# A change to a kernel

A Trainium2 kernel in Tile for eight cores. Each change is traced through the code before it is run; then its result is given, and at the end why.

## The inputs

From the reference program:

~~~python
kernel_name = 'mk_prb_d1_jaxref_r4_a3a1dd'
~~~

The reference program's inputs, by name, type and shape, before any split over the cores:

~~~text
L0_attn_x: bfloat16 [2, 2048, 256]
L0_attn_Wqk_t: bfloat16 [256, 256]
L0_attn_Wv_t: bfloat16 [256, 256]
L0_attn_Wo_t: bfloat16 [256, 256]
L0_attn_tau_t: bfloat16 [16, 1, 1]
L0_attn_Wqk_c: bfloat16 [256, 256]
L0_attn_Wv_c: bfloat16 [256, 256]
L0_attn_Wo_c: bfloat16 [256, 256]
L0_attn_tau_c: bfloat16 [8, 1, 1]
L0_attn_ln1_w: bfloat16 [256]
L0_attn_ln1_b: bfloat16 [256]
L0_attn_ln2_w: bfloat16 [256]
L0_attn_ln2_b: bfloat16 [256]
L0_attn_gamma1: bfloat16 [256]
L0_attn_gamma2: bfloat16 [256]
L0_ffn_router_W: bfloat16 [256, 8]
L0_ffn_router_b: bfloat16 [8]
L0_ffn_W1: bfloat16 [8, 256, 1024]
L0_ffn_b1: bfloat16 [8, 1024]
L0_ffn_W2: bfloat16 [8, 1024, 256]
L0_ffn_b2: bfloat16 [8, 256]
~~~

## The kernel

This version passes the check below. Parts that the changes do not touch are left out, as marked.

~~~python
import concourse.bass as bass
import concourse.tile as tile
from concourse import mybir
from concourse.libnrt import logical_to_physical_core_id
from concourse.masks import make_identity
from concourse.kernels.custom_comms.operand import get_peer_info
dt = mybir.dt
BF, F32 = dt.bfloat16, dt.float32
A = mybir.AluOpType
AF = mybir.ActivationFunctionType
AX = mybir.AxisListType
EPS = 1e-5
ALL = [list(range(8))]
def input_shard_spec():
    head4 = ("core_b", "hbm")
    return {
        "L0_attn_x": ("core_a", None, None),
        "L0_attn_Wqk_t": (None, head4),
        "L0_attn_Wv_t": (None, head4),
        "L0_attn_tau_t": (head4, None, None),
    }
def kernel(tc, ins, outs):
    nc = tc.nc
    V, S, G, PE, SY = nc.vector, nc.scalar, nc.gpsimd, nc.tensor, nc.sync
    out = outs[0]
    x = ins["L0_attn_x"]
    from contextlib import ExitStack
    es = ExitStack()
    with es:
        cst = es.enter_context(tc.sbuf_pool(name="cst", bufs=1))
        wk = es.enter_context(tc.sbuf_pool(name="wk", bufs=2))
        ep = es.enter_context(tc.sbuf_pool(name="ep", bufs=7))
        wpl = es.enter_context(tc.sbuf_pool(name="wpl", bufs=6))
        dr = es.enter_context(tc.tile_pool(name="dram", bufs=1, space=bass.MemoryType.DRAM))
        sp_ = es.enter_context(tc.psum_pool(name="sps", bufs=3))
        op_ = es.enter_context(tc.psum_pool(name="ops", bufs=1))
        mp_ = es.enter_context(tc.psum_pool(name="mps", bufs=1))
        def chip(arm):
            rank = arm.logical % 8
            return rank, [type(arm.pa).from_phys(logical_to_physical_core_id(arm.logical - rank + r, arm.node_id_4),
                                                 node_id=arm.node_id_4) for r in range(8)]
        def ct(shape, dtype, name):
            return cst.tile(shape, dtype, name=name)
        wide = [True]
        def misc():
            if wide[0]:
                return sp_.tile([128, 1024], F32, name="sm", tag="s")[:, 0:512]
            return mp_.tile([128, 512], F32, name="misc", tag="misc")[:]
        def miscb():
            if wide[0]:
                return sp_.tile([128, 2048], BF, name="smb", tag="s")[:, 0:1024]
            return mp_.tile([128, 1024], BF, name="miscb", tag="misc")[:]
        es.enter_context(tc.manual_schedule(engines={mybir.EngineType.PE, mybir.EngineType.Activation}))
        S.preload_act_table_set("natural_log_exp_and_others")
        idf = ct([128, 128], F32, "idf")
        with tc.high_priority(offset=600):
            make_identity(nc, idf[:])
        idb = ct([128, 128], BF, "idb")
        with tc.high_priority(offset=600):
            G.tensor_copy(idb[:], idf[:])
        epst = ct([128, 1], F32, "epst")
        G.memset(epst[:], EPS)
        warm = ct([128, 512], BF, "warm")
        V.memset(warm[:], 0.0)
        pbat = PE.partition_id() // 4
        vp = V.partition_id() // 4
        vbat, vb4 = vp * 4, vp * 512
        xt = [ct([128, 4, 256], BF, f"xt{P}") for P in range(4)]
        xv = x.rearrange("b (P q p) d -> (b P) p q d", P=4, q=4)
        for q in (0, 2):
            SY.dma_start(out=xt[0][:, q:q + 2], in_=xv[0][:, q:q + 2])
        for P in range(1, 4):
            SY.dma_start(out=xt[P][:], in_=xv[P])
        tau4 = ct([128, 4], BF, "tau4")
        S.dma_start(out=tau4[:], in_=ins["L0_attn_tau_t"].rearrange("h a b -> (a b) h").broadcast_to([128, 4]))
        vec = [ct([4, 128], BF, f"vec{i}") for i in range(2)]
        for i, n in enumerate(("ln1_w", "ln1_b")):
            S.dma_start(out=vec[0][2 * i:2 * i + 2], in_=ins["L0_attn_" + n].rearrange("(k p) -> k p", p=128))
        wq = ct([128, 2, 64], BF, "wq")
        S.dma_start(out=wq[:], in_=ins["L0_attn_Wqk_t"].rearrange("(k p) c -> p k c", p=128))
        wv = ct([128, 2, 64], BF, "wv")
        S.dma_start(out=wv[:], in_=ins["L0_attn_Wv_t"].rearrange("(k p) c -> p k c", p=128))
        pid = SY.partition_id()
        xo = ct([128, 4, 256], BF, "xo")
        SY.dma_start(out=xo[:], in_=x.rearrange("b (P q p) d -> (b q) p P d", P=4, q=4)[bass.ds(pid % 4, 1)][0])
        for i, n in enumerate(("ln2_w", "ln2_b")):
            SY.dma_start(out=vec[1][2 * i:2 * i + 2], in_=ins["L0_attn_" + n].rearrange("(k p) -> k p", p=128))
        rw = ct([128, 2, 8], BF, "rw")
        SY.dma_start(out=rw[:], in_=ins["L0_ffn_router_W"].rearrange("(k p) c -> p k c", p=128))
        rb = ct([128, 8], BF, "rb")
        SY.dma_start(out=rb[:], in_=ins["L0_ffn_router_b"].rearrange("(o c) -> o c", o=1).broadcast_to([128, 8]))
        b1r = ct([64, 128], BF, "b1r")
        SY.dma_start(out=b1r[:], in_=ins["L0_ffn_b1"].rearrange("e (f p) -> (e f) p", p=128))
        b2 = ct([8, 256], BF, "b2")
        SY.dma_start(out=b2[:], in_=ins["L0_ffn_b2"][:, :])
        wqc = ct([128, 2, 256], BF, "wqc")
        SY.dma_start(out=wqc[:], in_=ins["L0_attn_Wqk_c"].rearrange("(k p) c -> p k c", p=128))
        wvc = ct([128, 2, 256], BF, "wvc")
        SY.dma_start(out=wvc[:], in_=ins["L0_attn_Wv_c"].rearrange("(k p) c -> p k c", p=128))
        woc = ct([128, 2, 256], BF, "woc")
        SY.dma_start(out=woc[:], in_=ins["L0_attn_Wo_c"].rearrange("(k p) c -> p k c", p=128))
        gam1 = ct([128, 256], BF, "gam1")
        SY.dma_start(out=gam1[:], in_=ins["L0_attn_gamma1"].rearrange("(o c) -> o c", o=1).broadcast_to([128, 256]))
        gam2 = ct([128, 256], BF, "gam2")
        SY.dma_start(out=gam2[:], in_=ins["L0_attn_gamma2"].rearrange("(o c) -> o c", o=1).broadcast_to([128, 256]))
        tauc = ct([128, 2], BF, "tauc")
        tcv = ins["L0_attn_tau_c"].rearrange("(v k) a b -> k (a b) v", k=4)
        for k in range(4):
            SY.dma_start(out=tauc[32 * k:32 * k + 32], in_=tcv[k].broadcast_to([32, 2]), allow_slow_non_contiguous=True)
        wo = ct([128, 4, 256], BF, "wo")
        V.memset(wo[:], 0.0)
        wov = ins["L0_attn_Wo_t"].rearrange("(R h d) c -> h d R c", h=4, d=16)
        for h in range(4):
            SY.dma_start(out=wo[32 * h:32 * h + 16], in_=wov[h])
        def busy(n):
            if not wt:
                wt.append(mp_.tile([128, 512], F32, name="misc", tag="misc"))
            for _ in range(n):
                PE.matmul(wt[0][:], lhsT=warm[:, 0:128], rhs=warm[:], start=True, stop=True)
        wt = []
        wps = misc()
        for _ in range(15):
            PE.matmul(wps, lhsT=warm[:, 0:128], rhs=warm[:], start=True, stop=True)
        def rsq(out_ap, in_ap, bias=0.0):
            t = wk.tile([128, 4], F32, name="rsqt")
            n = in_ap.shape[1]
            S.activation(t[:, 0:n], in_ap, AF.Ln, bias=bias)
            S.activation(out_ap, t[:, 0:n], AF.Exp, scale=-0.5)
        lnv = ct([128, 8], F32, "lnv")
        def vectors(i):
            pv = miscb()
            PE.transpose(pv[:, 0:4], vec[i][:], idb[0:4, 0:4])
            V.tensor_copy(lnv[:, 4 * i:4 * i + 4], pv[:, 0:4])
        with tc.high_priority(offset=300):
            vectors(0)
        def lnc(i, k):
            return lnv[:, 2 * i + k:2 * i + k + 1]
        lb1 = ct([128, 2, 128], BF, "lb1")
        lb2 = ct([128, 2, 128], BF, "lb2")
        vb = ct([128, 64], F32, "vb")
        def vbias():
            pb = misc()
            for k in range(2):
                PE.matmul(pb[:, 0:64], lhsT=lb1[:, k, :], rhs=wv[:, k, :], start=(k == 0), stop=(k == 1))
            V.tensor_copy(vb[:], pb[:, 0:64])
        LT, RT, VA, LR = [], [], [], []
        for P in range(4):
            LR.append(ct([128, 1024], BF, f"LR{P}"))
            LT.append(LR[P][:, 0:512])
            RT.append(LR[P][:, 512:1024])
            VA.append(ct([128, 4, 4, 32], BF, f"VA{P}"))
            with tc.high_priority(offset=500 if P < 1 else 0):
                G.memset(VA[P][:, :, :, 16:32], 1.0)
        Lx = [ct([128, 4, 4, 32], BF, f"Lx{i}") for i in range(2)]
        Rx = [ct([128, 4, 4, 32], BF, f"Rx{i}") for i in range(2)]
        for i in range(2):
            with tc.high_priority(offset=500):
                G.memset(Lx[i][:, :, :, 16:32], 0.0)
                G.memset(Rx[i][:, :, :, 16:32], 0.0)
# ... lines 160 to 162 left out
        def build_wp():
            stau = ct([128, 4], F32, "stau")
            G.tensor_scalar(stau[:], tau4[:], 1e-18, 0.5, op0=A.max, op1=A.mult)
            S.activation(stau[:], stau[:], AF.Ln)
            S.activation(stau[:], stau[:], AF.Exp, scale=0.5)
            for k in range(2):
                V.scalar_tensor_tensor(
                    wp[:, k, 0:64].rearrange("p (h d) -> p h d", d=16),
                    wq[:, k, :].rearrange("p (h d) -> p h d", d=16), lnc(0, k),
                    stau[:].unsqueeze(2).broadcast_to([128, 4, 16]), op0=A.mult, op1=A.mult)
                V.tensor_scalar(wp[:, k, 64:128], wv[:, k, :], lnc(0, k), None, op0=A.mult)
            for k in range(2):
                S.copy(lb1[:, k, :], lnc(1, k).broadcast_to([128, 128]))
        mark = {}
        def prep(P):
            st = wk.tile([128, 4, 6], F32, name="st")
            mv = wk.tile([128, 4, 2], F32, name="mv")
            with ExitStack() as order:
                if P in mark:
                    order.enter_context(tc.issue_after(mark[P]))
                for q in range(4):
                    V.bn_stats(st[:, q, :], xt[P][:, q, :])
                    V.bn_aggr(mv[:, q, :], st[:, q, :])
            sc = wk.tile([128, 4], F32, name="sc")
            V.tensor_scalar(sc[:], mv[:, :, 1], 1.0 + EPS, EPS * EPS + EPS, op0=A.mult, op1=A.add)
            yield -1
            rsq(sc[:], sc[:])
            nm = wk.tile([128, 4], F32, name="nm")
            V.scalar_tensor_tensor(nm[:], mv[:, :, 0], -1.0, sc[:], op0=A.mult, op1=A.mult)
            z = wk.tile([128, 4, 256], BF, name="z")
            for q in range(4):
                zi = (V if P == 0 and q < 3 else G).tensor_scalar(z[:, q, :], xt[P][:, q, :], sc[:, q:q + 1], nm[:, q:q + 1],
                                                  op0=A.mult, op1=A.add)
                if P == 0 and q == 2:
                    mark[1] = zi.ins
            yield -1
            pz = miscb()
            for q in range(4):
                for k in range(2):
                    PE.transpose(pz[:, k * 512 + q * 128:k * 512 + q * 128 + 128], z[:, q, k * 128:k * 128 + 128], idb[:])
            zT = wk.tile([128, 2, 512], BF, name="zT")
            with ExitStack() as order:
                if P == 1:
                    order.enter_context(tc.issue_after(mark[3]))
                zi = V.tensor_copy(zT[:].rearrange("p k t -> p (k t)"), pz)
            if P == 0:
                mark[2] = zi.ins
            yield 1
            pr = misc()
            for q in range(4):
                for k in range(2):
                    PE.matmul(pr[:, q * 128:q * 128 + 128], lhsT=zT[:, k, q * 128:q * 128 + 128], rhs=wp[:, k, :],
                              start=(k == 0), stop=(k == 1))
            prv = pr.rearrange("p (q c h d) -> p q c h d", q=4, c=2, h=4)
            L, R = Lx[P % 2], Rx[P % 2]
            V.tensor_copy(L[:, :, :, 0:16], prv[:, :, 0])
            sq = wk.tile([128, 16, 16], F32, name="sq")
            Lv = L[:].rearrange("p q h d -> p (q h) d")
            Rv = R[:].rearrange("p q h d -> p (q h) d")
            if P < 1:
                S.copy(R[:, :, :, 0:16], prv[:, :, 0])
            else:
                G.tensor_copy(Rv[:, :, 0:16], Lv[:, :, 0:16])
            V.tensor_tensor(sq[:], Lv[:, :, 0:16], Lv[:, :, 0:16], op=A.mult)
            q2 = wk.tile([128, 16], F32, name="q2")
            V.tensor_reduce(q2[:], sq[:], axis=AX.X, op=A.add)
            V.tensor_scalar(Lv[:, :, 16], q2[:], -0.5, None, op0=A.mult)
            V.scalar_tensor_tensor(Lv[:, :, 17], q2[:], -0.5, Lv[:, :, 16], op0=A.mult, op1=A.subtract)
            ri = V.tensor_copy(Rv[:, :, 18:20], Lv[:, :, 16:18])
            with tc.issue_after(ri.ins):
                V.tensor_tensor(VA[P][:, :, :, 0:16], prv[:, :, 1],
                                vb[:].rearrange("p (h d) -> p h d", h=4).unsqueeze(1).broadcast_to([128, 4, 4, 16]), op=A.add)
            yield 2
            pl = miscb()
            for q in range(4):
                PE.transpose(pl[:, q * 128:q * 128 + 128], L[:, q].rearrange("p h d -> p (h d)"), idb[:])
            for q in range(4):
                PE.transpose(pl[:, 512 + q * 128:512 + q * 128 + 128], R[:, q].rearrange("p h d -> p (h d)"), idb[:])
            if P < 1:
                S.copy(LR[P][:, 512:1024], pl[:, 512:1024])
                mark[3] = mark[4] = mark[5] = V.tensor_copy(LR[P][:, 0:512], pl[:, 0:512]).ins
            else:
                V.tensor_copy(LR[P][:], pl)
        qcb = ct([128, 256], F32, "qcb")
        vcb = ct([128, 2], F32, "vcb")
        wqc2 = ct([128, 2, 256], BF, "wqc2")
        wvc2 = ct([128, 2, 256], BF, "wvc2")
        ones = ct([128, 128], F32, "ones")
        i32 = ct([128, 32], F32, "i32")
        tcs = ct([128, 2], F32, "tcs")
        def tailw():
            vectors(1)
            yield 1
            for k in range(2):
                G.tensor_copy(lb2[:, k, :], lnc(3, k).broadcast_to([128, 128]))
            with tc.issue_after(mark[5]):
                for R4 in range(4):
                    V.tensor_mul(wo[:, R4, :], wo[:, R4, :], gam1[:])
            pb2 = misc()
            for k in range(2):
                PE.matmul(pb2[:, 0:256], lhsT=lb2[:, k, :], rhs=wqc[:, k, :], start=(k == 0), stop=(k == 1))
            V.tensor_copy(qcb[:], pb2[:, 0:256])
            yield 1
            pb3 = misc()
            for m in range(2):
                for k in range(2):
                    PE.matmul(pb3[:, m:m + 1], lhsT=wvc[:, k, m * 128:m * 128 + 128], rhs=lb2[:, k, 0:1],
                              start=(k == 0), stop=(k == 1))
            V.tensor_copy(vcb[:], pb3[:, 0:2])
            for k in range(2):
                V.tensor_scalar(wqc2[:, k, :], wqc[:, k, :], lnc(2, k), None, op0=A.mult)
                V.tensor_scalar(wvc2[:, k, :], wvc[:, k, :], lnc(2, k), None, op0=A.mult)
                V.tensor_mul(woc[:, k, :], woc[:, k, :], gam2[:])
            yield 1
            V.tensor_scalar(tcs[:], tauc[:], 2048.0 ** -0.5, None, op0=A.mult)
            V.tensor_copy(i32[0:32, :], idf[0:32, 0:32])
            for k in range(1, 4):
                V.tensor_copy(i32[32 * k:32 * k + 32, :], idf[32 * k:32 * k + 32, 32 * k:32 * k + 32])
            V.memset(ones[:], 0.0)
            for k in range(4):
                V.memset(ones[32 * k:32 * k + 32, 32 * k:32 * k + 32], 1.0)
        snd = [ct([128, 1024], BF, f"snd{i}") for i in range(2)]
        snT = [ct([128, 16, 32], BF, f"snT{i}") for i in range(2)]
        NB, NO, SL = 16, 7, 64
        W1, W2 = ins["L0_ffn_W1"], ins["L0_ffn_W2"]
        xn = ct([128, 4, 256], F32, "xn")
        xnb = ct([128, 4, 256], BF, "xnb")
        xnT = ct([128, 2, 512], F32, "xnT")
# ... lines 291 to 295 left out
        XD = dr.tile([NB * SL, 256], BF, name="XD")
        YD = dr.tile([NB * SL, 256], BF, name="YD")
# ... lines 298 to 300 left out
        YDv = YD[:].rearrange("(n p) d -> n p d", p=128)
        zero_dma = SY.dma_start(out=XDv, in_=zer[:].unsqueeze(1).broadcast_to([128, NB // 2, 256])).ins
        xg = ct([128, NB // 2, 256], BF, "xg")
        xgT = ct([128, NB // 2, 2, 128], BF, "xgT")
# ... lines 305 to 308 left out
        rwf = ct([128, 2, 8], F32, "rwf")
        G.iota(i8[:], pattern=[[1, 8]], base=0, channel_multiplier=0, allow_small_or_imprecise_dtypes=True)
        G.iota(rk[:], pattern=[[-1, 8]], base=8, channel_multiplier=0, allow_small_or_imprecise_dtypes=True)
        G.memset(oneb[:], 1.0)
        G.affine_select(out=triu[:], in_=oneb[:], pattern=[[1, 128]], compare_op=A.is_gt, fill=0.0, base=0, channel_multiplier=-1)
        wtiles = {}
        worder = [(0, n) for n in range(2)]
        for n in range(0, 8 + NO + 2, 2):
            worder += [(1, m) for m in (n - 2, n - 1) if 0 <= m < 8 + NO]
            worder += [(0, m) for m in (n + 2, n + 3) if m < 8 + NO]
        wdone = min(i for i, (_, n) in enumerate(worder) if n >= 8)
        expert = {}
        def wload(which, n):
            w = wpl.tile([128, 2048], BF, name="w%d" % (which + 1), tag="w%d" % (which + 1))
            src = (W1.rearrange("e (k p) f -> e p k f", p=128), W2.rearrange("e (f p) c -> e p f c", p=128))[which]
            if n >= 8 and n not in expert:
                expert[n] = SY.value_load(exi[0:1, n - 8:n - 7], min_val=0, max_val=7)
            w = w[:].rearrange("p (k f) -> p k f", k=src.shape[2])
            SY.dma_start(out=w, in_=src[n] if n < 8 else src[bass.ds(expert[n], 1)][0])
            wtiles[which, n] = w
        def b3(ap):
            return ap.unsqueeze(2).broadcast_to([128, 4, 8])
        def b4(ap):
            return ap.unsqueeze(1).broadcast_to([128, 4, 8])
        gd = ct([128, 4, 8], F32, "gd")
        sel = ct([128, NO, 8], F32, "sel")
        def router():
            st = wk.tile([128, 4, 6], F32, name="st")
            mv = wk.tile([128, 4, 2], F32, name="mv")
            with tc.issue_after(mark[4]):
                for q in range(4):
                    V.bn_stats(st[:, q, :], xo[:, q, :])
                    V.bn_aggr(mv[:, q, :], st[:, q, :])
            so = ct([128, 4], F32, "so")
            V.tensor_scalar(so[:], mv[:, :, 1], EPS, None, op0=A.add)
            V.tensor_copy(rwf[:], rw[:])
            yield -1
            rsq(so[:], so[:])
            nmo = ct([128, 4], F32, "nmo")
            V.scalar_tensor_tensor(nmo[:], mv[:, :, 0], -1.0, so[:], op0=A.mult, op1=A.mult)
            for q in range(4):
                V.tensor_scalar(xn[:, q, :], xo[:, q, :], so[:, q:q + 1], nmo[:, q:q + 1], op0=A.mult, op1=A.add)
            for q in range(4):
                last = G.tensor_copy(xnb[:, q, :], xn[:, q, :]).ins
            with tc.issue_after(last):
                for i in range(2):
                    G.memset(snd[i][:], 0.0)
                    G.memset(snT[i][:], 0.0)
            yield -1
            for k in range(2):
                pt = misc()
                for q in range(4):
                    PE.transpose(pt[:, q * 128:q * 128 + 128], xn[:, q, k * 128:k * 128 + 128], idf[:])
                V.tensor_copy(xnT[:, k, :], pt)
                yield 1
            lg = ct([128, 4, 8], F32, "lg")
            for q0_ in (0, 2):
                plg = misc()
                for q in (q0_, q0_ + 1):
                    for k in range(2):
# ... lines 369 to 372 left out
                if q0_ == 0:
                    yield 1
            mx = ct([128, 4], F32, "mx")
            V.tensor_reduce(mx[:], lg[:], axis=AX.X, op=A.max)
            V.tensor_tensor(lg[:], lg[:], b3(mx[:]), op=A.subtract)
            sc8 = ct([128, 4, 8], F32, "sc8")
            V.scalar_tensor_tensor(sc8[:], lg[:], 0.0, b4(rk[:]), op0=A.is_ge, op1=A.mult)
            V.tensor_reduce(mx[:], sc8[:], axis=AX.X, op=A.max)
            oh = ct([128, 4, 8], F32, "oh")
            V.tensor_tensor(oh[:], sc8[:], b3(mx[:]), op=A.is_equal)
            ohb = ct([128, 4, 8], BF, "ohb")
            V.tensor_copy(ohb[:], oh[:])
            yield 1
            eg = ct([128, 4, 8], F32, "eg")
            S.activation(eg[:], lg[:], AF.Exp)
# ... lines 388 to 444 left out
            for q in range(4):
# ... lines 446 to 449 left out
                tc.add_manual_dep(si, zero_dma.name, sync, reason="rows are cleared first")
                sc_.append(si)
            rb_ = SY.dma_start(out=xg[:], in_=XDv).ins
            for si in sc_:
                tc.add_manual_dep(rb_, si.name, sync, reason="all rows are in place")
# ... lines 455 to 483 left out
        def moe():
# ... lines 485 to 493 left out
            def up(n):
                w1 = wtiles[0, n]
                hTs[n] = wk.tile([128, 8, SL], BF, name="hT", tag="hT", bufs=6)
                ph = misc()
                for f in range(8):
                    for k in range(2):
                        PE.matmul(ph[:, f * SL:f * SL + SL], lhsT=w1[:, k, f * 128:f * 128 + 128],
                                  rhs=xgT[:, n // 2, k, (n % 2) * SL:(n % 2) * SL + SL], start=(k == 0), stop=(k == 1))
                hb = wk.tile([128, 8, SL], BF, name="hb")
                V.tensor_tensor(hb[:], ph.rearrange("p (f t) -> p f t", f=8),
                                b1T[:, n, :].unsqueeze(2).broadcast_to([128, 8, SL]), op=A.add)
                V.tensor_scalar(hTs[n][:], hb[:], 0.0, None, op0=A.max)
            def down(p):
                py = misc()
                ns = [n for n in (2 * p, 2 * p + 1) if n < 8 + NO]
                for f in range(8):
                    for n in ns:
                        j = n % 2
                        PE.matmul(py[SL * j:SL * j + SL, 0:256], lhsT=hTs[n][:, f, :],
                                  rhs=wtiles[1, n][:, f, :], start=(f == 0), stop=(f == 7), tile_position=(0, SL * j))
                ys = wk.tile([128, 256], BF, name="ys", bufs=4)
                w = SL * len(ns)
                V.tensor_copy(ys[0:w, :], py[0:w, 0:256])
                G.dma_start(out=YDv[p][0:w], in_=ys[0:w, :])
# ... lines 518 to 533 left out
        TPAIRS = []
        TS = {pr_: ct([128, 4, 4, 4, 128], BF, "TS%d%d" % pr_) for pr_ in TPAIRS}
        Scur, Ecur, Ocur = {}, {}, {}
        steps = [(P, J) for P in range(4) for J in range(16) if (J // 4, P) not in TPAIRS]
        def emit_S(k, keep_warm=0):
            P, J = steps[k]
            JP, Jq = J // 4, J % 4
            s = [sp_.tile([128, 1024], F32, name="s", tag="s") for _ in range(2)]
            for _ in range(keep_warm):
                PE.matmul(s[0][:, 0:512], lhsT=warm[:, 0:128], rhs=warm[:], start=True, stop=True)
            for h in (2, 0, 3, 1):
                PE.matmul(s[h // 2][:, (h % 2) * 512:(h % 2) * 512 + 512],
                          lhsT=LT[JP][32 * h:32 * h + 32, Jq * 128:Jq * 128 + 128],
                          rhs=RT[P][32 * h:32 * h + 32, :], start=True, stop=True, tile_position=(32 * h, 0))
            Scur[k] = s
        def emit_exp(k):
            e = [ep.tile([128, 1024], BF, name="e", tag="e") for _ in range(2)]
            for i in range(2):
                S.activation(e[i][:], Scur[k][i][:], AF.Exp)
            Ecur[k] = e
        def emit_AV(k):
            P, J = steps[k]
# ... lines 556 to 558 left out
            if first:
                Ocur[P] = op_.tile([128, 512], F32, name="O", tag="O")
            O = Ocur[P]
# ... lines 562 to 575 left out
        def emit_T(k, half):
            P, J = steps[k]
            JP, Jq = J // 4, J % 4
            tp = miscb()
            for h in range(2):
                for b in range(4):
                    PE.transpose(tp[:, (4 * h + b) * 128:(4 * h + b) * 128 + 128],
                                 Ecur[k][half][:, h * 512 + b * 128:h * 512 + b * 128 + 128], idb[:])
            for h in range(2):
                V.tensor_copy(TS[(P, JP)][:, :, 2 * half + h, Jq, :],
                              tp[:, 512 * h:512 * h + 512].rearrange("p (b j) -> p b j", b=4))
        def finish(P, rcs):
            oT = wk.tile([128, 16, 32], F32, name="oT")
            V.transpose(oT[:].rearrange("p n d -> p (n d)"), Ocur[P][:])
            rcp = wk.tile([128, 16], F32, name="rcp")
# ... lines 591 to 611 left out
            x1 = wk.tile([128, 256], F32, name="x1")
            x1s[P] = x1
            V.tensor_tensor(x1[:], px[:, 0:256], xn[:, P, :], op=A.add)
            st = wk.tile([128, 6], F32, name="st2")
            mv = wk.tile([128, 2], F32, name="mv2")
            V.bn_stats(st[:], x1[:])
            V.bn_aggr(mv[:], st[:])
            sc = wk.tile([128, 1], F32, name="sc2")
            yield 2
            rsq(sc[:], mv[:, 1:2], epst[:])
            z2 = wk.tile([128, 256], BF, name="z2")
            V.tensor_scalar(z2[:], x1[:], mv[:, 0:1], sc[:], op0=A.subtract, op1=A.mult)
            if P < 3:
                V.tensor_tensor(base[:, P, :], base[:, P, :], x1[:], op=A.add)
            yield -1
            pt = miscb()
            for k in range(2):
                PE.transpose(pt[:, k * 128:k * 128 + 128], z2[:, k * 128:k * 128 + 128], idb[:])
            z2T = wk.tile([128, 2, 128], BF, name="z2T")
            V.tensor_copy(z2T[:].rearrange("p k t -> p (k t)"), pt[:, 0:256])
            yield 1
            pq = misc()
            for k in range(2):
                PE.matmul(pq[:, 0:256], lhsT=z2T[:, k, :], rhs=wqc2[:, k, :], start=(k == 0), stop=(k == 1))
            qf = wk.tile([128, 256], BF, name="qf")
            V.tensor_tensor(qf[:], pq[:, 0:256], qcb[:], op=A.add)
            def values():
                for m in range(2):
                    for k in range(2):
                        PE.matmul(pq[:, 256 + m * 128:384 + m * 128], lhsT=wvc2[:, k, m * 128:m * 128 + 128], rhs=z2T[:, k, :],
                                  start=(k == 0), stop=(k == 1))
                for m in range(2):
                    V.tensor_scalar(vT[:, m, P * 128:P * 128 + 128], pq[:, 256 + m * 128:384 + m * 128], vcb[:, m:m + 1], None,
                                    op0=A.add)
            if P < 3:
                values()
            yield 1
            pg = misc()
            for m in range(2):
                for k in range(4):
                    c0 = m * 128 + 32 * k
                    PE.matmul(pg[32 * k:32 * k + 32, m * 32:m * 32 + 32], lhsT=qf[:, c0:c0 + 32], rhs=qf[:, c0:c0 + 32],
                              start=True, stop=True, tile_position=(0, 32 * k))
            gi = V.tensor_tensor(gacc[:], gacc[:], pg[:, 0:64], op=A.add)
            last_gram.append(gi.ins)
            if P == 3:
                values()
                busy(9)
        last_gram, x1s = [], {}
        lanes = []
        def add(prio, g, ready, isprep=False, npe=0):
            lanes.append([prio, ready, g, isprep, npe])
            lanes.sort(key=lambda t: t[0])
        def stage(ln, k):
            try:
                if ln[0] <= 5:
                    with tc.high_priority(offset=40):
                        d = next(ln[2])
                else:
                    d = next(ln[2])
                ln[1] = k + abs(d)
                return d
            except StopIteration:
                lanes.remove(ln)
                return 0
        def advance(k, force=False):
            for ln in list(lanes):
                if ln[4] and ln[1] <= k:
                    ln[4] -= 1
                    stage(ln, k)
                    break
            for ln in list(lanes):
                if not ln[4] and (ln[1] <= k or (force and ln[3])):
                    if stage(ln, k) >= 0:
                        return
        p0, p1 = prep(0), prep(1)
        def first(g):
            with tc.high_priority(offset=400):
                next(g, None)
        first(p0)
        first(p0)
        with tc.high_priority(offset=300):
            build_wp()
        next(p1)
        first(p0)
        with tc.high_priority(offset=300):
            vbias()
        next(p1)
# ... lines 700 to 703 left out
        next(p1)
        wt.clear()
        for which, n in worder[:wdone]:
            wload(which, n)
        wide[0] = False
        add(1, p1, 0, True)
        add(2, prep(2), 0, True, 2)
        add(3, prep(3), 1, True, 2)
        add(5, router(), 3, npe=2)
        add(6, tailw(), 9)
        moe_added = False
        emit_S(0)
        NS = len(steps)
        for k in range(NS):
            P, J = steps[k]
            emit_exp(k)
            if k + 1 < NS:
                need = max(steps[k + 1][0], steps[k + 1][1] // 4)
                while any(0 < l[0] <= need and l[3] for l in lanes):
                    advance(k, force=True)
                emit_S(k + 1)
            advance(k)
            if k >= NS - 4 and not lanes:
                busy(3)
            emit_AV(k)
            if not moe_added and not any(l[0] == 5 for l in lanes) and k > 6:
                add(6, router_b(), k + 1)
                add(7, moe(), max(k, 23))
                moe_added = True
            while k == NS - 1 and any(l[0] > 5 for l in lanes):
                advance(k + 64)
            if k == NS - 1 or steps[k + 1][0] != P:
                add(-1, finish(P, None), k)
        wide[0] = True
        k = NS
        while lanes:
            advance(k)
            k += 1
        with tc.issue_after(last_gram[-1]):
            V.tensor_tensor(base[:, 3, :], base[:, 3, :], x1s[3][:], op=A.add)
        gr = ct([128, 8, 64], F32, "gr")
        with tc.collective(replica_groups=ALL, shared_outs=[gr[:]], sems=1) as cc:
            (sem,) = cc.sems
            cc.remote_dma_broadcast_einops(gr[:], gacc[:], remote_sem=sem, repeat="R p f -> S p R f")
            cc.wait_inc(sem, 16, acquire=[gr[:]])
        Gm = ct([128, 64], F32, "Gm")
        V.tensor_reduce(Gm[:], gr[:, bass.ds(vbat, 4), :].rearrange("p r f -> p f r"), axis=AX.X, op=A.add)
        Gd = ct([128, 2, 32], F32, "Gd")
        V.tensor_tensor(Gd[:], Gm[:].rearrange("p (g d) -> p g d", d=32), i32[:].unsqueeze(1).broadcast_to([128, 2, 32]), op=A.mult)
        pqd = misc()
        PE.matmul(pqd[:, 0:64], lhsT=ones[:], rhs=Gd[:].rearrange("p g d -> p (g d)"), start=True, stop=True)
        busy(8)
        u = ct([128, 2, 32], F32, "u")
        V.scalar_tensor_tensor(u[:].rearrange("p g d -> p (g d)"), Gm[:], -2.0, pqd[:, 0:64], op0=A.mult, op1=A.add)
        V.tensor_tensor(u[:], u[:], tcs[:].unsqueeze(2).broadcast_to([128, 2, 32]), op=A.mult)
        um = ct([128, 2], F32, "um")
        V.tensor_reduce(um[:], u[:], axis=AX.X, op=A.min)
        us = ct([128, 2], F32, "us")
        for m in range(2):
            S.activation(u[:, m, :], u[:, m, :], AF.Exp, bias=um[:, m:m + 1], scale=-1.0, accum_out=us[:, m:m + 1])
        ur = ct([128, 2], F32, "ur")
        V.reciprocal(ur[:], us[:])
        ab = ct([128, 2, 32], BF, "ab")
        V.tensor_tensor(ab[:], u[:], ur[:].unsqueeze(2).broadcast_to([128, 2, 32]), op=A.mult)
        T = ct([128, 2, 256], BF, "T")
        for m in range(2):
            pT = misc()
            for k in range(4):
                sl = slice(32 * k, 32 * k + 32)
                PE.matmul(pT[sl, 0:256], lhsT=ab[sl, m, :], rhs=woc[sl, m, :],
                          start=True, stop=True, tile_position=(32 * k, 32 * k))
            if m:
                S.copy(T[:, m, :], pT[:, 0:256])
            else:
                V.tensor_copy(T[:, m, :], pT[:, 0:256])
        fin = ct([128, 4, 256], BF, "fin")
        for P in range(4):
            pf = misc()
            for m in range(2):
                PE.matmul(pf[:, 0:256], lhsT=vT[:, m, P * 128:P * 128 + 128], rhs=T[:, m, :], start=(m == 0), stop=(m == 1))
            V.tensor_tensor(fin[:, P, :], pf[:, 0:256], base[:, P, :], op=A.add)
        with tc.collective(replica_groups=ALL, shared_outs=[t[:] for t in fr], sems=4) as cc:
            for arm in tc.SwitchCoreId([mybir.EngineType.Pool]):
                rank, pas = chip(arm)
                peer = get_peer_info(arm.pa, pas[0])
                for P in range(4):
                    cc.remote_dma(fr[P][:, rank, :], fin[:, P, :], remote_sem=cc.sems[P],
                                  pid=peer.peer_pid, routing_id=peer.peer_routing_id, dma_engine_mask=peer.peer_dma_mask)
                if rank == 0:
                    total = sum(bin(get_peer_info(pa, pas[0]).peer_dma_mask).count("1") for pa in pas)
                    for P in range(4):
                        cc.wait_inc(cc.sems[P], total, acquire=[fr[P][:]])
        ov = out.rearrange("b (P q p) d -> P b p q d", P=4, q=4)
        for P in range(4):
            for b in range(2):
                (SY if b else S).dma_start(out=ov[P, b], in_=fr[P][:, 4 * b:4 * b + 4])
~~~

## The check

Each version is built for the chip and then run in the instruction-level simulator with its race detector on. The run must end, and the outputs must be finite and agree with the reference within bounds. A version can fail by a data race, a semaphore race, a deadlock, NaN or inf, wrong values, a read of memory that it has not written, or a refusal by the build. The simulator fills memory that was never written with NaN and refuses most reads of bytes that still belong to an earlier tile. Tile gives a tile its slot at its first write; tiles of one tag take their slots in the order in which the code first writes them, while other ready work may be reordered; a deadlock over slots is found when the kernel is built.

## Change 1, to the kernel above

~~~diff
--- before.py
+++ after.py
@@ -59,14 +59,17 @@
         with tc.high_priority(offset=600):
             G.tensor_copy(idb[:], idf[:])
         epst = ct([128, 1], F32, "epst")
-        G.memset(epst[:], EPS)
+        eps2 = ct([128, 1], F32, "eps2")
+        with tc.high_priority(offset=600):
+            G.memset(epst[:], EPS)
+            G.memset(eps2[:], EPS * EPS + EPS)
         warm = ct([128, 512], BF, "warm")
         V.memset(warm[:], 0.0)
         pbat = PE.partition_id() // 4
         vp = V.partition_id() // 4
         vbat, vb4 = vp * 4, vp * 512
         xt = [ct([128, 4, 256], BF, f"xt{P}") for P in range(4)]
-        xv = x.rearrange("b (P q p) d -> (b P) p q d", P=4, q=4)
+        xv = x.rearrange("b (P p q) d -> (b P) p q d", P=4, q=4)
         for q in (0, 2):
             SY.dma_start(out=xt[0][:, q:q + 2], in_=xv[0][:, q:q + 2])
         for P in range(1, 4):
@@ -82,7 +85,7 @@
         S.dma_start(out=wv[:], in_=ins["L0_attn_Wv_t"].rearrange("(k p) c -> p k c", p=128))
         pid = SY.partition_id()
         xo = ct([128, 4, 256], BF, "xo")
-        SY.dma_start(out=xo[:], in_=x.rearrange("b (P q p) d -> (b q) p P d", P=4, q=4)[bass.ds(pid % 4, 1)][0])
+        SY.dma_start(out=xo[:], in_=x.rearrange("b (P p q) d -> (b q) p P d", P=4, q=4)[bass.ds(pid % 4, 1)][0])
         for i, n in enumerate(("ln2_w", "ln2_b")):
             SY.dma_start(out=vec[1][2 * i:2 * i + 2], in_=ins["L0_attn_" + n].rearrange("(k p) -> k p", p=128))
         rw = ct([128, 2, 8], BF, "rw")
@@ -121,11 +124,16 @@
         wps = misc()
         for _ in range(15):
             PE.matmul(wps, lhsT=warm[:, 0:128], rhs=warm[:], start=True, stop=True)
-        def rsq(out_ap, in_ap, bias=0.0):
+        def rsq(out_ap, in_ap, bias, scale=1.0):
             t = wk.tile([128, 4], F32, name="rsqt")
             n = in_ap.shape[1]
-            S.activation(t[:, 0:n], in_ap, AF.Ln, bias=bias)
+            S.activation(t[:, 0:n], in_ap, AF.Ln, bias=bias, scale=scale)
             S.activation(out_ap, t[:, 0:n], AF.Exp, scale=-0.5)
+        def moments(mv, xx):
+            st = wk.tile([128, 4, 6], F32, name="st")
+            for q in range(4):
+                V.bn_stats(st[:, q, :], xx[:, q, :])
+                V.bn_aggr(mv[:, q, :], st[:, q, :])
         lnv = ct([128, 8], F32, "lnv")
         def vectors(i):
             pv = miscb()
@@ -174,39 +182,49 @@
             for k in range(2):
                 S.copy(lb1[:, k, :], lnc(1, k).broadcast_to([128, 128]))
         mark = {}
+        mvg = ct([128, 3, 4, 2], F32, "mvg")
+        scg = ct([128, 3, 4], F32, "scg")
+        def group():
+            with tc.issue_after(mark[3]):
+                for i, xx in enumerate((xt[2], xt[3], xo)):
+                    moments(mvg[:, i], xx)
+            yield -2
+            lv = wk.tile([128, 3, 4], F32, name="lv")
+            S.activation(lv[:, 0:2, :], mvg[:, 0:2, :, 1], AF.Ln, bias=eps2[:], scale=1.0 + EPS)
+            S.activation(lv[:, 2, :], mvg[:, 2, :, 1], AF.Ln, bias=epst[:])
+            S.activation(scg[:], lv[:], AF.Exp, scale=-0.5)
         def prep(P):
-            st = wk.tile([128, 4, 6], F32, name="st")
-            mv = wk.tile([128, 4, 2], F32, name="mv")
-            with ExitStack() as order:
-                if P in mark:
-                    order.enter_context(tc.issue_after(mark[P]))
-                for q in range(4):
-                    V.bn_stats(st[:, q, :], xt[P][:, q, :])
-                    V.bn_aggr(mv[:, q, :], st[:, q, :])
-            sc = wk.tile([128, 4], F32, name="sc")
-            V.tensor_scalar(sc[:], mv[:, :, 1], 1.0 + EPS, EPS * EPS + EPS, op0=A.mult, op1=A.add)
-            yield -1
-            rsq(sc[:], sc[:])
-            nm = wk.tile([128, 4], F32, name="nm")
-            V.scalar_tensor_tensor(nm[:], mv[:, :, 0], -1.0, sc[:], op0=A.mult, op1=A.mult)
+            if P < 2:
+                mv = wk.tile([128, 4, 2], F32, name="mv")
+                with ExitStack() as order:
+                    if P in mark:
+                        order.enter_context(tc.issue_after(mark[P]))
+                    moments(mv, xt[P])
+                yield -1
+                sc = wk.tile([128, 4], F32, name="sc")
+                rsq(sc[:], mv[:, :, 1], eps2[:], 1.0 + EPS)
+            else:
+                mv, sc = mvg[:, P - 2], scg[:, P - 2, :]
             z = wk.tile([128, 4, 256], BF, name="z")
             for q in range(4):
-                zi = (V if P == 0 and q < 3 else G).tensor_scalar(z[:, q, :], xt[P][:, q, :], sc[:, q:q + 1], nm[:, q:q + 1],
-                                                  op0=A.mult, op1=A.add)
+                zi = (V if q < (3, 0, 2, 0)[P] else G).tensor_scalar(z[:, q, :], xt[P][:, q, :], mv[:, q, 0:1], sc[:, q:q + 1],
+                                                                     op0=A.subtract, op1=A.mult)
                 if P == 0 and q == 2:
                     mark[1] = zi.ins
             yield -1
-            pz = miscb()
-            for q in range(4):
-                for k in range(2):
-                    PE.transpose(pz[:, k * 512 + q * 128:k * 512 + q * 128 + 128], z[:, q, k * 128:k * 128 + 128], idb[:])
             zT = wk.tile([128, 2, 512], BF, name="zT")
+            pz, kb = (sp_.tile([128, 2048], BF, name="smb", tag="s")[:], 1024) if P == 0 else (miscb(), 512)
+            for k in range(2):
+                for q in range(4):
+                    PE.transpose(pz[:, k * kb + q * 128:k * kb + q * 128 + 128], z[:, q, k * 128:k * 128 + 128], idb[:])
             with ExitStack() as order:
                 if P == 1:
                     order.enter_context(tc.issue_after(mark[3]))
-                zi = V.tensor_copy(zT[:].rearrange("p k t -> p (k t)"), pz)
-            if P == 0:
-                mark[2] = zi.ins
+                if P == 0:
+                    V.tensor_copy(zT[:, 0, :], pz[:, 0:512])
+                    S.copy(zT[:, 1, :], pz[:, kb:kb + 512])
+                else:
+                    V.tensor_copy(zT[:].rearrange("p k t -> p (k t)"), pz)
             yield 1
             pr = misc()
             for q in range(4):
@@ -229,18 +247,20 @@
             V.tensor_scalar(Lv[:, :, 16], q2[:], -0.5, None, op0=A.mult)
             V.scalar_tensor_tensor(Lv[:, :, 17], q2[:], -0.5, Lv[:, :, 16], op0=A.mult, op1=A.subtract)
             ri = V.tensor_copy(Rv[:, :, 18:20], Lv[:, :, 16:18])
-            with tc.issue_after(ri.ins):
+            with ExitStack() as order:
+                if P < 1:
+                    order.enter_context(tc.issue_after(ri.ins))
                 V.tensor_tensor(VA[P][:, :, :, 0:16], prv[:, :, 1],
                                 vb[:].rearrange("p (h d) -> p h d", h=4).unsqueeze(1).broadcast_to([128, 4, 4, 16]), op=A.add)
             yield 2
-            pl = miscb()
+            pl, kb = (sp_.tile([128, 2048], BF, name="smb", tag="s")[:], 1024) if P == 0 else (miscb(), 512)
             for q in range(4):
                 PE.transpose(pl[:, q * 128:q * 128 + 128], L[:, q].rearrange("p h d -> p (h d)"), idb[:])
             for q in range(4):
-                PE.transpose(pl[:, 512 + q * 128:512 + q * 128 + 128], R[:, q].rearrange("p h d -> p (h d)"), idb[:])
+                PE.transpose(pl[:, kb + q * 128:kb + q * 128 + 128], R[:, q].rearrange("p h d -> p (h d)"), idb[:])
             if P < 1:
-                S.copy(LR[P][:, 512:1024], pl[:, 512:1024])
-                mark[3] = mark[4] = mark[5] = V.tensor_copy(LR[P][:, 0:512], pl[:, 0:512]).ins
+                S.copy(LR[P][:, 0:512], pl[:, 0:512])
+                mark[3] = V.tensor_copy(LR[P][:, 512:1024], pl[:, kb:kb + 512]).ins
             else:
                 V.tensor_copy(LR[P][:], pl)
         qcb = ct([128, 256], F32, "qcb")
@@ -255,7 +275,7 @@
             yield 1
             for k in range(2):
                 G.tensor_copy(lb2[:, k, :], lnc(3, k).broadcast_to([128, 128]))
-            with tc.issue_after(mark[5]):
+            with tc.issue_after(mark[3]):
                 for R4 in range(4):
                     V.tensor_mul(wo[:, R4, :], wo[:, R4, :], gam1[:])
             pb2 = misc()
@@ -269,18 +289,20 @@
                     PE.matmul(pb3[:, m:m + 1], lhsT=wvc[:, k, m * 128:m * 128 + 128], rhs=lb2[:, k, 0:1],
                               start=(k == 0), stop=(k == 1))
             V.tensor_copy(vcb[:], pb3[:, 0:2])
-            for k in range(2):
-                V.tensor_scalar(wqc2[:, k, :], wqc[:, k, :], lnc(2, k), None, op0=A.mult)
-                V.tensor_scalar(wvc2[:, k, :], wvc[:, k, :], lnc(2, k), None, op0=A.mult)
-                V.tensor_mul(woc[:, k, :], woc[:, k, :], gam2[:])
-            yield 1
-            V.tensor_scalar(tcs[:], tauc[:], 2048.0 ** -0.5, None, op0=A.mult)
-            V.tensor_copy(i32[0:32, :], idf[0:32, 0:32])
-            for k in range(1, 4):
-                V.tensor_copy(i32[32 * k:32 * k + 32, :], idf[32 * k:32 * k + 32, 32 * k:32 * k + 32])
-            V.memset(ones[:], 0.0)
-            for k in range(4):
-                V.memset(ones[32 * k:32 * k + 32, 32 * k:32 * k + 32], 1.0)
+            with tc.issue_after(mark[3]):
+                for k in range(2):
+                    V.tensor_scalar(wqc2[:, k, :], wqc[:, k, :], lnc(2, k), None, op0=A.mult)
+                    V.tensor_scalar(wvc2[:, k, :], wvc[:, k, :], lnc(2, k), None, op0=A.mult)
+                    V.tensor_mul(woc[:, k, :], woc[:, k, :], gam2[:])
+            yield 1
+            with tc.issue_after(mark[3]):
+                V.tensor_scalar(tcs[:], tauc[:], 2048.0 ** -0.5, None, op0=A.mult)
+                V.tensor_copy(i32[0:32, :], idf[0:32, 0:32])
+                for k in range(1, 4):
+                    V.tensor_copy(i32[32 * k:32 * k + 32, :], idf[32 * k:32 * k + 32, 32 * k:32 * k + 32])
+                V.memset(ones[:], 0.0)
+                for k in range(4):
+                    V.memset(ones[32 * k:32 * k + 32, 32 * k:32 * k + 32], 1.0)
         snd = [ct([128, 1024], BF, f"snd{i}") for i in range(2)]
         snT = [ct([128, 16, 32], BF, f"snT{i}") for i in range(2)]
         NB, NO, SL = 16, 7, 64
@@ -333,21 +355,9 @@
         gd = ct([128, 4, 8], F32, "gd")
         sel = ct([128, NO, 8], F32, "sel")
         def router():
-            st = wk.tile([128, 4, 6], F32, name="st")
-            mv = wk.tile([128, 4, 2], F32, name="mv")
-            with tc.issue_after(mark[4]):
-                for q in range(4):
-                    V.bn_stats(st[:, q, :], xo[:, q, :])
-                    V.bn_aggr(mv[:, q, :], st[:, q, :])
-            so = ct([128, 4], F32, "so")
-            V.tensor_scalar(so[:], mv[:, :, 1], EPS, None, op0=A.add)
             V.tensor_copy(rwf[:], rw[:])
-            yield -1
-            rsq(so[:], so[:])
-            nmo = ct([128, 4], F32, "nmo")
-            V.scalar_tensor_tensor(nmo[:], mv[:, :, 0], -1.0, so[:], op0=A.mult, op1=A.mult)
-            for q in range(4):
-                V.tensor_scalar(xn[:, q, :], xo[:, q, :], so[:, q:q + 1], nmo[:, q:q + 1], op0=A.mult, op1=A.add)
+            for q in range(4):
+                V.tensor_scalar(xn[:, q, :], xo[:, q, :], mvg[:, 2, q, 0:1], scg[:, 2, q:q + 1], op0=A.subtract, op1=A.mult)
             for q in range(4):
                 last = G.tensor_copy(xnb[:, q, :], xn[:, q, :]).ins
             with tc.issue_after(last):
@@ -643,10 +653,8 @@
                 for m in range(2):
                     V.tensor_scalar(vT[:, m, P * 128:P * 128 + 128], pq[:, 256 + m * 128:384 + m * 128], vcb[:, m:m + 1], None,
                                     op0=A.add)
-            if P < 3:
-                values()
-            yield 1
-            pg = misc()
+            yield 1
+            pg = pq
             for m in range(2):
                 for k in range(4):
                     c0 = m * 128 + 32 * k
@@ -654,8 +662,8 @@
                               start=True, stop=True, tile_position=(0, 32 * k))
             gi = V.tensor_tensor(gacc[:], gacc[:], pg[:, 0:64], op=A.add)
             last_gram.append(gi.ins)
+            values()
             if P == 3:
-                values()
                 busy(9)
         last_gram, x1s = [], {}
         lanes = []
@@ -707,9 +715,10 @@
             wload(which, n)
         wide[0] = False
         add(1, p1, 0, True)
-        add(2, prep(2), 0, True, 2)
-        add(3, prep(3), 1, True, 2)
-        add(5, router(), 3, npe=2)
+        add(0.5, group(), 0, npe=2)
+        add(2, prep(2), 3, True, 1)
+        add(3, prep(3), 4, True, 1)
+        add(5, router(), 5, npe=1)
         add(6, tailw(), 9)
         moe_added = False
         emit_S(0)
@@ -719,7 +728,7 @@
             emit_exp(k)
             if k + 1 < NS:
                 need = max(steps[k + 1][0], steps[k + 1][1] // 4)
-                while any(0 < l[0] <= need and l[3] for l in lanes):
+                while any(l[3] and l[0] <= need for l in lanes):
                     advance(k, force=True)
                 emit_S(k + 1)
             advance(k)
@@ -793,7 +802,7 @@
                     total = sum(bin(get_peer_info(pa, pas[0]).peer_dma_mask).count("1") for pa in pas)
                     for P in range(4):
                         cc.wait_inc(cc.sems[P], total, acquire=[fr[P][:]])
-        ov = out.rearrange("b (P q p) d -> P b p q d", P=4, q=4)
+        ov = out.rearrange("b (P p q) d -> P b p q d", P=4, q=4)
         for P in range(4):
             for b in range(2):
                 (SY if b else S).dma_start(out=ov[P, b], in_=fr[P][:, 4 * b:4 * b + 4])
~~~

### Trace

1. Hunks in order.
 - `eps2`: new [128,1] F32 tile; `epst` and `eps2` are memset on GpSimd at high priority.
 - `xv`, `xo` and (last hunk) `ov`: `(P q p)` becomes `(P p q)`.
 - `rsq`: gains `scale`, and `bias` becomes required. `moments` is factored out (tag `st`).
 - `group`: new, with `mvg`, `scg` and `lv`. `prep` keeps its own statistics only for P<2, and z becomes (x−m)·s.
 - P=0 `pz` and `pl`: a whole two-bank `s` tile, `kb`=1024, with copies split between V and S.
 - `VA` ordering edge: kept only for P=0. `mark[2]`, `mark[4]` and `mark[5]` go.
 - `tailw`: V work is put behind `mark[3]`. `router`: reads `mvg`/`scg`.
 - `finish`: `pg = pq`, and `values()` moves after the gram.
 - Lanes: `group` at 0.5, new ready values and npe counts, and a changed `need` test.

2. Token order. Row (P,p,q) now lands at `xt[P][p,q]`. The input shard by "core_a" leaves one batch entry per core, since `xv[P]` uses only indices 0..3. `xo` picks q = pid%4 for every P, and `fr[P][:, rank, :]` is written back through `ov[P, b]` with rank = 4b+q. For P=2, p=5, q=3 all three views name row 2·512+5·4+3. Keys are summed over in attention, so their permutation is harmless, and query column q·128+p still pairs with the core owning q. The lines of `finish` that exchange heads are left out. The printed views agree with each other.

3. Statistics arithmetic. Old: Ln(v(1+EPS)+EPS²+EPS). New: `scale=1.0 + EPS`, `bias=eps2[:]`, which is func(scale·in+bias), the same value. The router row uses `bias=epst[:]` with scale 1, the old v+EPS. `rsq(sc[:], mv[:, 1:2], epst[:])` in `finish` still supplies a bias. Both eps tiles are fully written by `G.memset` before any reader in code. For P=2 and 3, `mvg[:, P - 2]` is [128,4,2], rows 0 and 1, matching `(xt[2], xt[3], xo)`; the router takes row 2. Both pointer scalars in z are fp32, start at partition 0 and are one per partition, so they share a dtype as required.

4. Could a lane read `scg` before `group` writes it? Lanes by k:
 - k=0: `group` stage one (npe 2→1, ready 2), then `p1` does `pr`, ready 2.
 - k=1: nothing.
 - k=2: `group` stage two emits Ln, Ln, Exp and ends; `p1` does `pl` and ends.
 - k=3: steps[4] needs 1, and no prep lane ≤1 remains, so `LT[1]` exists. `prep(2)` emits z.
 - k=4: `prep(3)` emits z; `prep(2)` does zT.
 - k=5: `router` stage one; `prep(2)` does `pr`, ready 7.
 - k=6: `prep(3)` does zT.
 - k=7: steps[8] needs 2; the forced advance finishes `prep(2)`, then `prep(3)` does `pr`.
 - k=11: need becomes 3, and any remaining `prep(3)` stage is forced.

 Every read of `scg` is emitted after its Exp at k=2, and Tile derives the dependency. The new test `l[3] and l[0] <= need` excludes `group` and `finish`, whose l[3] is False.

5. The marks. `mark[1]` is set in the second `first(p0)`, before `next(p1)`. `mark[3]` is set in `p0`'s last stage; lines just before the third `next(p1)` are left out, but that stage read `mark[3]` before the change too. It is a V instruction in both versions, so the `issue_after` blocks, which trace V work, get queue edges to an earlier V instruction. `group` and `tailw` run later still. No printed reader of marks 2, 4 or 5 survives.

6. Activation is manually ordered. `S.copy(zT[:, 1, :], ...)` follows `build_wp`'s activations and waits for PE transposes of z, which V and GpSimd make without needing that copy. `p1`'s `rsq` follows, waiting on V statistics behind `mark[1]`. At k=2 `lv` waits on V `moments` behind `mark[3]`, whose PE inputs were emitted earlier. No edge points backwards.

7. PSUM for P=0. [128,2048] BF is 4096 bytes, the size of the F32 `s` tiles: 3·2+1+1 = 8 banks. k=1 starts at element 1024, byte 2048, the second bank. The Trainium skill says two engines on one bank and quadrant at once collide; V reads bank 0 of `pz` and S bank 1, and for `pl` the reverse. `pl[:, kb:kb + 512]` holds R and goes to `LR[:, 512:1024]`, and L goes to `LR[:, 0:512]`. Both spans are fully written by transposes. For P=1, kb=512 matches `miscb()`.

8. Does `pg = pq` deadlock the single `misc` slot? With `wide[0]` False, `pq` now lives across `yield 1`. Any other lane's `misc()` matmul placed in PE order between those stages would wait for a slot freed only by later PE work. The `pq` stage at step a returns 1, so `advance` returns at once. At a+1 the first loop looks for npe lanes: those of `group`, `prep` and `router` were used by k=5, and `router_b`, `moe` and `finish` have none. The second loop then meets priority −1 first, ready a+1, so the gram stage is next. `busy(3)` requires `not lanes`. Forced advances end by k=11, before the first `finish` at k=15. In the closing `while`, a `finish` lane still comes first. For P=3 `wide[0]` is True and `pq` is an `s` tile with no competing lane. The suspected cycle has no interloper.

9. Reuse inside `pq`. `qf` reads columns 0:256, then gram writes 0:64, `gi` reads them, and `values()` writes 256:512. Those are one tile and one bank, so Tile serialises PE against V. `start=True` clears the bank's bits, but every gram matmul is single and each `values` pair runs k=0, k=1 without another start between, so no open sum is lost. `z2T` stays live one stage longer, with two slots.

10. Remaining places. Dropping the `VA` edge for P≥1 leaves the data dependencies on `prv` and `vb`. `st` is written five times through two slots, each consumed in its own `moments`. `so` and `nmo` have no printed reader left; parts of `router` are left out. Space growth is a few hundred bytes.

11. Weighing. The riskiest access is the gram write into `pq` after a yield; `lanes.sort(key=lambda t: t[0])` with priority −1 and the spent npe counts keep other `misc` users out. No fault was found; unseen lines leave some doubt. The forecast is a pass.

Verdict before the run: it passes the check (chance of passing: 82 in 100).

### Result

The version passed the check.

## Why change 1 passed

A near version deadlocked:

~~~text
concourse.bass_interp.DeadlockException: Deadlock detected!
Tile w1_418 (needed by I-419, InstDMACopy from kernel.py::349) is waiting for a slot of tag 'w1' (without tag= or offset=, a tile's tag is its name) of pool 'wpl' (bufs=6); all of that tag's slots are held by w1_398, w1_400, w1_402, w1_404, w1_410, w1_412.
Tile w2_936 (needed by I-937, InstDMACopy from kernel.py::349) is waiting for a slot of tag 'w2' (without tag= or offset=, a tile's tag is its name) of pool 'wpl' (bufs=6); all of that tag's slots are held by w2_406, w2_408, w2_414, w2_416, w2_422, w2_424.
[cut]
~~~

From that version to this one:

~~~diff
--- before.py
+++ after.py
@@ -655,5 +655,5 @@
                                     op0=A.add)
             yield 1
-            pg = misc()
+            pg = pq
             for m in range(2):
                 for k in range(4):
~~~

It holds because the gram product reuses the tile that is already open. For P<3 `wide[0]` is False, so `misc()` takes tag `misc` of `mp_`, which has `bufs=1`. Change 1 moves `values()` after the gram, so `pq` is still to be written by PE and read by Vector once the gram is done. `pg = pq` asks for no slot. The priority −1 of `finish` makes its next stage the first lane served, so no other `misc` user is issued in between.

The near version differs only in `pg = misc()`. There the gram's first matmul needs the one slot held by `pq`. `pq` is released only after `values()`, whose matmuls stand behind the gram in PE's manually fixed order. That is a cycle. The printed message is cut and names only `w1` and `w2` of `wpl`, six slots each. Likely these are followers: with PE stopped, `up` and `down` release no weights.

Before change 1 the same `pg = misc()` was safe, because `values()` ran before it for P<3. For P=3 the tile came from tag `s` with three slots. The deciding rule, one slot kept until its last access, comes from the code and the stated slot behaviour.

The trace in hindsight. The forecast was right, and step 8 decided it: `pq` lives across `yield 1` in a one-slot tag, and `pg = pq` with the lane order leaves no later claimant. It looked for other lanes and did not spell out that a fresh `misc()` for the gram itself would close the cycle, though its rule covers that.

Recounted: 8 PSUM banks, five `moments` calls, npe lanes spent by k=5.

Step 4's lane table and step 5 lean on the left-out lines before the third `next(p1)`; step 2 leans on left-out lines of `finish`. The pass settles, in the build and the simulator, the token order, the marks and the slot order. Chip behaviour was not run.

To carry over. When work on a PSUM tile is moved past a later allocation of the same one-slot tag, check whether that allocation now waits on a tile whose last use comes after it on the same fixed-order engine.
